# A change to a kernel

A Trainium2 kernel in Tile for eight cores. Each change is traced through the code before it is run; then its result is given, and at the end why.

## The inputs

From the reference program:

~~~python
kernel_name = 'mk_xattn_ffn_d1_seqx_r4_842b16'
~~~

The reference program's inputs, by name, type and shape, before any split over the cores:

~~~text
x: bfloat16 [8, 512, 256]
ctx_1024: bfloat16 [8, 512, 256]
L0_xattn_wq: bfloat16 [256, 256]
L0_xattn_bq: bfloat16 [256]
L0_xattn_wk: bfloat16 [256, 256]
L0_xattn_bk: bfloat16 [256]
L0_xattn_wv: bfloat16 [256, 256]
L0_xattn_bv: bfloat16 [256]
L0_xattn_wo: bfloat16 [256, 256]
L0_xattn_bo: bfloat16 [256]
L0_ffn_Wg: bfloat16 [256, 8]
L0_ffn_bg: bfloat16 [8]
L0_ffn_W1: bfloat16 [8, 256, 512]
L0_ffn_b1: bfloat16 [8, 512]
L0_ffn_W2: bfloat16 [8, 512, 256]
L0_ffn_b2: bfloat16 [8, 256]
~~~

## The kernel

This version passes the check below.

~~~python
import ml_dtypes
import numpy as np
import concourse.bass as bass
import concourse.tile as tile
from concourse import mybir
BF = mybir.dt.bfloat16
F32 = mybir.dt.float32
ACT = mybir.ActivationFunctionType
ALU = mybir.AluOpType
AX = mybir.AxisListType
ET = mybir.EngineType
NH, DH, D, T, E, HID = 16, 16, 256, 512, 8, 512
NC = 4
SAFE = 64.0
def input_shard_spec():
    ax = ("core_a", "core_b", "hbm")
    return {"x": (ax, None, None), "ctx_1024": (ax, None, None)}
def _consts():
    c = np.zeros((128, 128 + 128 + 128), np.float32)
    c[:, :128] = np.eye(128)
    for j in range(4):
        c[32 * j + 16, 128 + 32 * j : 128 + 32 * j + 32] = 1.0
        for g in range(4):
            c[32 * j : 32 * j + 16, 256 + 32 * g + j] = 1.0
    return c.astype(ml_dtypes.bfloat16)
def kernel(tc: tile.TileContext, ins: dict, outs: list) -> None:
    nc = tc.nc
    out = outs[0]
    consts_d = nc.inline_tensor(_consts(), name="kconsts")
    nc.scalar.preload_act_table_set("natural_log_exp_and_others")
    gd = [nc.dram_tensor(f"gdram{c}", [E, 128], BF) for c in range(NC)]
    with (
        tc.sbuf_pool(name="res", bufs=1) as res,
        tc.sbuf_pool(name="pt", bufs=6) as ptp,
        tc.sbuf_pool(name="wk", bufs=2) as wk,
        tc.psum_pool(name="ps", bufs=2) as ps,
        tc.manual_schedule(engines={ET.PE, ET.Activation}),
    ):
        def psS(dt=F32, shape=(128, 2, 512)):
            return ps.tile(list(shape), dt, tag="s", name="s", bufs=3)
        def psM(shape, dt=F32):
            return ps.tile(list(shape), dt, tag="m", name="m", bufs=2)
        x_sb = res.tile([128, 4, D], BF, name="x_sb")
        ctx_sb = res.tile([128, 4, D], BF, name="ctx_sb")
        w_sb = {k: res.tile([128, 2, D], BF, name="w_" + k) for k in "qkvo"}
        cst = res.tile([128, 384], BF, name="cst")
        b1r = res.tile([32, 128], BF, name="b1r")
        bqr = res.tile([4, 128], BF, name="bqr")
        bkr = res.tile([4, 128], BF, name="bkr")
        bv_bc = res.tile([128, D], BF, name="bv_bc")
        bg_bc = res.tile([128, E], BF, name="bg_bc")
        wg_sb = res.tile([128, 2, E], BF, name="wg_sb")
        b2_sb = res.tile([128, D], BF, name="b2_sb")
        w1_sb = res.tile([128, 2 * E, HID], BF, name="w1_sb")
        w2_sb = res.tile([128, 4 * E, D], BF, name="w2_sb")
        wqT = res.tile([128, 2, NH, 32], BF, name="wqT")
        wkT = res.tile([128, 2, NH, 32], BF, name="wkT")
        wvT = res.tile([128, 2, D], BF, name="wvT")
        wop = res.tile([128, 2, NH, 32], BF, name="wop")
        woT = res.tile([128, 4, D], BF, name="woT")
        vaug = res.tile([128, 4, NH, 32], BF, name="vaug")
        qT = res.tile([128, 4, T], BF, name="qT")
        kT = res.tile([128, 4, T], BF, name="kT")
        ident, sel, blk = cst[:, 0:128], cst[:, 128:256], cst[:, 256:384]
        xv = ins["x"][0].rearrange("(t p) d -> p t d", p=128)
        def wload(eng, k):
            eng.dma_start(out=w_sb[k][:], in_=ins["L0_xattn_w" + k].rearrange("(o p) i -> p o i", p=128))
        nc.gpsimd.memset(bqr[:], 0.0)
        nc.gpsimd.memset(bkr[:], 0.0)
        nc.gpsimd.memset(bkr[:].rearrange("g (j d) -> g j d", d=32)[:, :, 16:17], 1.0)
        nc.scalar.dma_start(out=x_sb[:, 0:1, :], in_=xv[:, 0:1, :])
        nc.sync.dma_start(out=cst[:], in_=consts_d[:, :])
        nc.sync.dma_start(out=ctx_sb[:], in_=ins["ctx_1024"][0].rearrange("(t p) d -> p t d", p=128))
        wload(nc.scalar, "k")
        wload(nc.sync, "q")
        nc.gpsimd.dma_start(out=bqr[:].rearrange("g (j d) -> g j d", d=32)[:, :, 0:16], in_=ins["L0_xattn_bq"].rearrange("(g j d) -> g j d", g=4, j=4))
        nc.gpsimd.dma_start(out=bkr[:].rearrange("g (j d) -> g j d", d=32)[:, :, 0:16], in_=ins["L0_xattn_bk"].rearrange("(g j d) -> g j d", g=4, j=4))
        wload(nc.scalar, "v")
        nc.sync.dma_start(out=x_sb[:, 1:4, :], in_=xv[:, 1:4, :])
        nc.gpsimd.dma_start(out=bv_bc[:], in_=ins["L0_xattn_bv"][:].partition_broadcast(128))
        nc.sync.dma_start(out=b1r[:], in_=ins["L0_ffn_b1"].rearrange("e (h p) -> (e h) p", p=128))
        wload(nc.sync, "o")
        nc.gpsimd.dma_start(out=bg_bc[:], in_=ins["L0_ffn_bg"][:].partition_broadcast(128))
        nc.sync.dma_start(out=wg_sb[:], in_=ins["L0_ffn_Wg"].rearrange("(k p) e -> p k e", p=128))
        w1v = ins["L0_ffn_W1"].rearrange("e (k p) h -> p (e k) h", p=128)
        w2v = ins["L0_ffn_W2"].rearrange("e (h p) d -> p (e h) d", p=128)
        for i in range(2):
            nc.sync.dma_start(out=w1_sb[:, 8 * i : 8 * i + 8, :], in_=w1v[:, 8 * i : 8 * i + 8, :])
        for i in range(2):
            nc.sync.dma_start(out=w2_sb[:, 16 * i : 16 * i + 16, :], in_=w2v[:, 16 * i : 16 * i + 16, :])
        cpw = res.tile([128, 8], F32, name="cpw")
        cex = res.tile([128, 8], F32, name="cex")
        iot = res.tile([128, E], F32, name="iot")
        onec = res.tile([128, 1], BF, name="onec")
        gTs = res.tile([128, NC, 128], BF, name="gTs")
        gpad = res.tile([128, NC, 128], BF, name="gpad")
        nc.vector.memset(wkT[:], 0.0)
        nc.vector.memset(cpw[:], -0.5)
        nc.gpsimd.memset(wqT[:], 0.0)
        nc.gpsimd.memset(vaug[:, :, :, 16:32], 1.0)
        nc.gpsimd.memset(wop[:], 0.0)
        nc.gpsimd.memset(cex[:], float(np.e))
        nc.gpsimd.memset(b2_sb[:], 0.0)
        nc.gpsimd.memset(gpad[:], 0.0)
        nc.gpsimd.memset(onec[:], 1.0)
        for e in range(E):
            nc.gpsimd.memset(iot[:, e : e + 1], float(e))
        nc.sync.dma_start(out=b2_sb[0:E, :], in_=ins["L0_ffn_b2"][:, :])
        def ln_rows(src, dst, tg):
            st = wk.tile([128, 6], F32, name="st" + tg)
            mv = wk.tile([128, 2], F32, name="mv" + tg)
            ve = wk.tile([128, 1], F32, name="ve" + tg)
            rs = wk.tile([128, 1], F32, name="rs" + tg)
            nc.vector.bn_stats(out=st[:], in_=src)
            nc.vector.bn_aggr(out=mv[:], in_=st[:])
            nc.vector.tensor_scalar(out=ve[:], in0=mv[:, 1:2], scalar1=1e-5, scalar2=None, op0=ALU.add)
            nc.gpsimd.tensor_tensor(out=rs[:], in0=ve[:], in1=cpw[:, 0:1], op=ALU.pow)
            nc.vector.tensor_scalar(out=dst, in0=src, scalar1=mv[:, 0:1], scalar2=rs[:, 0:1], op0=ALU.subtract, op1=ALU.mult)
        def wtrans(k, dst, eng):
            pt = psM((128, 2, D), BF)
            for kb in range(2):
                for o in range(2):
                    nc.tensor.transpose(pt[:, kb, o * 128 : (o + 1) * 128], w_sb[k][:, o, kb * 128 : (kb + 1) * 128], ident)
            if k in "qk":
                o_ap, i_ap = dst[:, :, :, 0:16], pt[:].rearrange("p k (h d) -> p k h d", d=16)
            else:
                o_ap, i_ap = dst[:], pt[:]
            if eng is nc.scalar:
                nc.scalar.copy(out=o_ap, in_=i_ap)
            else:
                nc.vector.tensor_copy(out=o_ap, in_=i_ap)
        xn = res.tile([128, 4, D], BF, name="xn")
        xnT = res.tile([128, 2, T], BF, name="xnT")
        ctxT = res.tile([128, 2, T], BF, name="ctxT")
        bT = res.tile([128, 40], F32, name="bT")
        wqv = wqT[:].rearrange("p k h d -> p k (h d)")
        wkv = wkT[:].rearrange("p k h d -> p k (h d)")
        def q_trans(c):
            pt = psM((128, 2, 128), BF)
            for k in range(2):
                nc.tensor.transpose(pt[:, k, :], xn[:, c, k * 128 : (k + 1) * 128], ident)
            nc.vector.tensor_copy(out=xnT[:, :, c * 128 : (c + 1) * 128], in_=pt[:])
        def q_proj(c):
            p_ = psM((128, 4, 128))
            for g in range(4):
                for kb in range(2):
                    nc.tensor.matmul(p_[:, g, :], lhsT=wqv[:, kb, g * 128 : (g + 1) * 128], rhs=xnT[:, kb, c * 128 : (c + 1) * 128], start=kb == 0, stop=kb == 1)
            nc.vector.tensor_tensor(
                out=qT[:, :, c * 128 : (c + 1) * 128], in0=p_[:],
                in1=bT[:, 32:36].rearrange("p (g o) -> p g o", o=1).to_broadcast([128, 4, 128]), op=ALU.add,
            )
        def k_proj(g, eng):
            p_ = psM((128, T))
            for kb in range(2):
                nc.tensor.matmul(p_[:], lhsT=wkv[:, kb, g * 128 : (g + 1) * 128], rhs=ctxT[:, kb, :], start=kb == 0, stop=kb == 1)
            if eng is nc.vector:
                nc.vector.tensor_scalar(out=kT[:, g, :], in0=p_[:], scalar1=bT[:, 36 + g : 37 + g], scalar2=None, op0=ALU.add)
            else:
                nc.scalar.activation(out=kT[:, g, :], in_=p_[:], func=ACT.Identity, bias=bT[:, 36 + g : 37 + g])
        def v_proj(t2):
            p_ = psM((128, 2, D))
            for ti in range(2):
                t = 2 * t2 + ti
                for kb in range(2):
                    nc.tensor.matmul(p_[:, ti, :], lhsT=ctxT[:, kb, t * 128 : (t + 1) * 128], rhs=wvT[:, kb, :], start=kb == 0, stop=kb == 1)
            nc.vector.tensor_tensor(
                out=vaug[:, 2 * t2 : 2 * t2 + 2, :, 0:16],
                in0=p_[:].rearrange("p t (h d) -> p t h d", d=16),
                in1=bv_bc[:].rearrange("p (o h d) -> p o h d", o=1, d=16).to_broadcast([128, 2, NH, DH]),
                op=ALU.add,
            )
        def bias_trans():
            bpt = psM((128, 40), BF)
            nc.tensor.transpose(bpt[:, 32:36], bqr[:], ident[0:4, 0:4])
            nc.tensor.transpose(bpt[:, 36:40], bkr[:], ident[0:4, 0:4])
            nc.tensor.transpose(bpt[:, 0:32], b1r[:], ident[0:32, 0:32])
            nc.vector.tensor_copy(out=bT[:], in_=bpt[:])
        def wo_prep():
            for o in range(2):
                pt = psM((128, 4, 128), BF)
                for g in range(4):
                    nc.tensor.transpose(pt[:, g, :], wop[:, o, 4 * g : 4 * g + 4, :].rearrange("p h d -> p (h d)"), ident)
                nc.vector.tensor_copy(out=woT[:, :, o * 128 : (o + 1) * 128], in_=pt[:])
            nc.sync.dma_start(out=woT[16:17, 0, :], in_=ins["L0_xattn_bo"].rearrange("(o d) -> o d", o=1))
        def S(i):
            c, g = divmod(i, 4)
            ss = [psS(), psS()]
            for kb in range(4):
                for j in range(4):
                    nc.tensor.matmul(
                        ss[j // 2][:, j % 2, kb * 128 : (kb + 1) * 128],
                        lhsT=kT[32 * j : 32 * j + 32, g, kb * 128 : (kb + 1) * 128],
                        rhs=qT[32 * j : 32 * j + 32, g, c * 128 : (c + 1) * 128],
                        start=True, stop=True,
                    )
            return ss
        def EXP(s_):
            pt = ptp.tile([128, 2, 4, 128], BF, name="pt")
            nc.scalar.activation(out=pt[:].rearrange("p a b q -> p a (b q)"), in_=s_[:], func=ACT.Exp, scale=0.25)
            return pt
        U = [res.tile([128, 4, 128], BF, name=f"U{c}") for c in range(NC)]
        def PV(i, pts):
            c, g = divmod(i, 4)
            pv = psM((128, 128))
            for kb in range(4):
                for j in range(4):
                    nc.tensor.matmul(
                        pv[32 * j : 32 * j + 32, :], lhsT=vaug[:, kb, 4 * g + j, :], rhs=pts[j // 2][:, j % 2, kb, :],
                        start=kb == 0, stop=kb == 3,
                    )
            nc.vector.tensor_copy(out=U[c][:, g, :], in_=pv[:])
        x1 = [res.tile([128, D], F32, name=f"x1_{c}") for c in range(NC)]
        xn2T = [res.tile([128, 2, 128], BF, name=f"xn2T{c}") for c in range(NC)]
        ha = [res.tile([128, E, 4, 128], BF, name=f"ha{c}") for c in range(NC)]
        G = [res.tile([128, E, 128], BF, name=f"G{c}") for c in range(NC)]
        attnT = [res.tile([128, 4, 128], BF, name=f"attnT{c}") for c in range(NC)]
        xn2 = [res.tile([128, D], BF, name=f"xn2_{c}") for c in range(NC)]
        def ch_sel(c):
            z = psM((128, 512))
            nc.tensor.matmul(z[:], lhsT=sel, rhs=U[c][:].rearrange("p g q -> p (g q)"), start=True, stop=True)
            rz = wk.tile([128, 512], BF, name="rz")
            with nc.allow_low_precision("softmax scale"):
                nc.vector.reciprocal(out=rz[:], in_=z[:])
            nc.vector.tensor_tensor(out=attnT[c][:].rearrange("p g q -> p (g q)"), in0=U[c][:].rearrange("p g q -> p (g q)"), in1=rz[:], op=ALU.mult)
        def ch_out(c):
            p_ = psM((128, D))
            for g in range(4):
                nc.tensor.matmul(p_[:], lhsT=attnT[c][:, g, :], rhs=woT[:, g, :], start=g == 0, stop=g == 3)
            nc.vector.tensor_tensor(out=x1[c][:], in0=p_[:], in1=x_sb[:, c, :], op=ALU.add)
            ln_rows(x1[c][:], xn2[c][:], "2")
        def ch_tr(c):
            pt = psM((128, 2, 128), BF)
            for k in range(2):
                nc.tensor.transpose(pt[:, k, :], xn2[c][:, k * 128 : (k + 1) * 128], ident)
            nc.vector.tensor_copy(out=xn2T[c][:], in_=pt[:])
        def ch_lg(c):
            lg = psM((128, E))
            for kb in range(2):
                nc.tensor.matmul(lg[:], lhsT=xn2T[c][:, kb, :], rhs=wg_sb[:, kb, :], start=kb == 0, stop=kb == 1)
            z = wk.tile([128, E], F32, name="z")
            nc.vector.tensor_tensor(out=z[:], in0=lg[:], in1=bg_bc[:], op=ALU.add)
            m8 = wk.tile([128, 8], F32, name="m8")
            ix = wk.tile([128, 8], mybir.dt.uint32, name="ix")
            nc.vector.max(out=m8[:], in_=z[:])
            nc.vector.max_index(out=ix[:], in_max=m8[:], in_values=z[:])
            P = nc.gpsimd
            zs = wk.tile([128, E], F32, name="zs")
            P.tensor_scalar(out=zs[:], in0=z[:], scalar1=m8[:, 0:1], scalar2=0.2, op0=ALU.subtract, op1=ALU.mult)
            pr = wk.tile([128, E], F32, name="pr")
            P.tensor_tensor(out=pr[:], in0=cex[:], in1=zs[:], op=ALU.pow)
            ixf = wk.tile([128, 2], F32, name="ixf")
            P.tensor_copy(out=ixf[:], in_=ix[:, 0:2])
            mk = wk.tile([128, E], F32, name="mk")
            mk2 = wk.tile([128, E], F32, name="mk2")
            P.tensor_scalar(out=mk[:], in0=iot[:], scalar1=ixf[:, 0:1], scalar2=None, op0=ALU.is_equal)
            P.tensor_scalar(out=mk2[:], in0=iot[:], scalar1=ixf[:, 1:2], scalar2=None, op0=ALU.is_equal)
            P.tensor_tensor(out=mk[:], in0=mk[:], in1=mk2[:], op=ALU.add)
            ssum = wk.tile([128, 1], F32, name="ssum")
            nc.vector.tensor_reduce(out=ssum[:], in_=pr[:], axis=AX.X, op=ALU.add)
            pm = wk.tile([128, E], F32, name="pm")
            P.tensor_tensor(out=pm[:], in0=pr[:], in1=mk[:], op=ALU.mult)
            den = wk.tile([128, 1], F32, name="den")
            nc.vector.tensor_reduce(out=den[:], in_=pm[:], axis=AX.X, op=ALU.add)
            nc.vector.scalar_tensor_tensor(out=den[:], in0=ssum[:], scalar=1e-9, in1=den[:], op0=ALU.mult, op1=ALU.add)
            nc.vector.reciprocal(out=den[:], in_=den[:])
            nc.vector.tensor_scalar(out=gpad[:, c, 0:E], in0=pm[:], scalar1=den[:, 0:1], scalar2=None, op0=ALU.mult)
        def ch_gt(c):
            gp = psM((128, 128), BF)
            nc.tensor.transpose(gp[:], gpad[:, c, :], ident)
            nc.vector.tensor_copy(out=gTs[:, c, :], in_=gp[:])
            nc.sync.dma_start(out=gd[c][:, :], in_=gTs[0:E, c, :])
            nc.sync.dma_start(out=G[c][:], in_=gd[c][:, :].partition_broadcast(128))
        def w1_unit(c, e, pool):
            hp = pool((128, 4, 128)) if pool is psM else psS()[:, 0, :].rearrange("p (h q) -> p h q", h=4)
            for hb in range(4):
                for kb in range(2):
                    nc.tensor.matmul(hp[:, hb, :], lhsT=w1_sb[:, 2 * e + kb, hb * 128 : (hb + 1) * 128], rhs=xn2T[c][:, kb, :], start=kb == 0, stop=kb == 1)
            nc.vector.tensor_tensor(
                out=ha[c][:, e], in0=hp[:] if pool is psM else hp,
                in1=bT[:, 4 * e : 4 * e + 4].rearrange("p (h o) -> p h o", o=1).to_broadcast([128, 4, 128]), op=ALU.add,
            )
        sq = res.tile([128, 2, 4, T], BF, name="sq")
        def guard_sq():
            nc.gpsimd.tensor_tensor(out=sq[:, 1], in0=kT[:], in1=kT[:], op=ALU.mult)
            nc.gpsimd.tensor_tensor(out=sq[:, 0], in0=qT[:], in1=qT[:], op=ALU.mult)
        mxt = res.tile([128, 2], F32, name="mxt")
        def guard_n2(i):
            n2 = psM((128, T))
            for g in range(4):
                nc.tensor.matmul(n2[32 * g : 32 * g + 32, :], lhsT=blk[:, 32 * g : 32 * g + 32], rhs=sq[:, i, g, :], start=True, stop=True)
            nc.vector.tensor_reduce(out=mxt[:, i : i + 1], in_=n2[:], axis=AX.X, op=ALU.max)
        fi = res.tile([1, 1], mybir.dt.int32, name="fi")
        def guard_flag():
            fl = res.tile([128, 1], BF, name="fl")
            nc.vector.tensor_scalar(out=fl[:], in0=mxt[:, 0:1], scalar1=mxt[:, 1:2], scalar2=float((4 * SAFE) ** 2), op0=ALU.mult, op1=ALU.is_gt)
            fp = psM((1, 1))
            nc.tensor.matmul(fp[:], lhsT=fl[:], rhs=onec[:], start=True, stop=True)
            nc.vector.tensor_copy(out=fi[:], in_=fp[:])
        wtrans("k", wkT, nc.scalar)
        for t2 in range(2):
            pt = psS(BF, (128, 2, 256))
            for k in range(2):
                for b in range(2):
                    nc.tensor.transpose(pt[:, k, b * 128 : (b + 1) * 128], ctx_sb[:, 2 * t2 + b, k * 128 : (k + 1) * 128], ident)
            if t2 == 0:
                nc.scalar.copy(out=ctxT[:, :, 0:256], in_=pt[:])
            else:
                nc.vector.tensor_copy(out=ctxT[:, :, 256:512], in_=pt[:])
        ln_rows(x_sb[:, 0, :], xn[:, 0, :], "1")
        wtrans("q", wqT, nc.scalar)
        bias_trans()
        q_trans(0)
        k_proj(0, nc.scalar)
        q_proj(0)
        nxt = S(0)
        wtrans("v", wvT, nc.vector)
        k_proj(1, nc.vector)
        for c in range(1, 4):
            ln_rows(x_sb[:, c, :], xn[:, c, :], "1")
        nc.gpsimd.tensor_copy(out=wop[:, :, :, 0:16], in_=w_sb["o"][:].rearrange("p o (h d) -> p o h d", d=16))
        body = {}
        def at(i, *fs):
            body.setdefault(i, []).extend(fs)
        at(0, lambda: v_proj(0), lambda: v_proj(1), lambda: k_proj(2, nc.vector))
        at(1, lambda: k_proj(3, nc.vector), lambda: q_trans(1))
        at(2, lambda: q_proj(1), lambda: q_trans(2))
        at(3, lambda: q_proj(2), lambda: q_trans(3), lambda: q_proj(3))
        at(4, lambda: wo_prep())
        at(6, lambda: guard_n2(1))
        at(9, lambda: guard_n2(0))
        at(10, lambda: guard_flag())
        spec = []
        def att(i, *fs):
            spec.append((i, fs))
        for c in range(3):
            b = 4 * c + 4
            att(b, lambda c=c: ch_sel(c))
            att(b + 1, lambda c=c: ch_out(c))
            att(b + 3, lambda c=c: ch_tr(c), lambda c=c: ch_lg(c))
            att(b + 5, lambda c=c: ch_gt(c))
        w1s = {}
        order = [(c, e) for c in range(4) for e in range(8)]
        n_in = 0
        for b in range(7, 16):
            w1s[b] = order[n_in : n_in + 2]
            n_in += 2
        def attention(nxt, fillers):
            prev = None
            for i in range(16):
                p0 = EXP(nxt[0])
                n2 = S(i + 1) if i < 15 else None
                p1 = EXP(nxt[1])
                w = list(w1s.get(i, []))
                if prev is not None:
                    PV(i - 1, prev)
                if fillers:
                    for f in body.get(i, []):
                        f()
                if w and i % 4 == 0:
                    w1_unit(*w.pop(0), psM)
                for b, fs in spec:
                    if b == i:
                        for f in fs:
                            f()
                for ce in w:
                    w1_unit(*ce, psM)
                if i == 4 and fillers:
                    guard_sq()
                prev, nxt = (p0, p1), n2
            PV(15, prev)
        attention(nxt, True)
        flag = nc.values_load(fi[0:1, 0:1], min_val=0, max_val=128)
        with tc.If(flag > 0):
            mneg = res.tile([128, 4, 4, 4], F32, name="mneg")
            mnb = res.tile([128, 4, 4, 4], BF, name="mnb")
            for qb in range(4):
                for g in range(4):
                    for j in range(4):
                        p_ = psM((128, T))
                        nc.tensor.matmul(
                            p_[:], lhsT=qT[32 * j : 32 * j + 32, g, qb * 128 : (qb + 1) * 128],
                            rhs=kT[32 * j : 32 * j + 32, g, :], start=True, stop=True,
                        )
                        nc.vector.tensor_reduce(out=mneg[:, qb, j, g : g + 1], in_=p_[:], axis=AX.X, op=ALU.max)
            nc.vector.tensor_scalar(out=mnb[:], in0=mneg[:], scalar1=-1.0, scalar2=None, op0=ALU.mult)
            for j in range(4):
                p_ = psM((4, T), BF)
                for qb in range(4):
                    nc.tensor.transpose(p_[:, qb * 128 : (qb + 1) * 128], mnb[:, qb, j, :], ident)
                mT = wk.tile([4, T], BF, name="mT")
                nc.vector.tensor_copy(out=mT[:], in_=p_[:])
                for g in range(4):
                    nc.sync.dma_start(out=qT[32 * j + 16 : 32 * j + 17, g, :], in_=mT[g : g + 1, :])
            attention(S(0), False)
        rest = order[n_in:]
        done = 0
        rg = [list(range(8))]
        every = [res.tile([128, 8, D], BF, name=f"every{c}") for c in range(NC)]
        mine = [res.tile([128, D], BF, name=f"mine{c}") for c in range(NC)]
        def gelu(c, e2):
            hT = ptp.tile([128, 2, 4, 128], BF, name="hT")
            nc.scalar.activation(out=hT[:].rearrange("p a b q -> p (a b q)"), in_=ha[c][:, 2 * e2 : 2 * e2 + 2].rearrange("p a b q -> p (a b q)"), func=ACT.Gelu)
            hg = ptp.tile([128, 2, 4, 128], BF, name="hg")
            for a in range(2):
                eng = nc.gpsimd if (a == 1 and e2 % 4 != 3) else nc.vector
                eng.tensor_tensor(
                    out=hg[:, a], in0=hT[:, a],
                    in1=G[c][:, 2 * e2 + a, :].rearrange("p (o q) -> p o q", o=1).to_broadcast([128, 4, 128]), op=ALU.mult,
                )
            return hg
        ys = {}
        def w2(c, e2, hg):
            if e2 == 0:
                ys[c] = psS()[:, 0, 0:D]
                nc.tensor.matmul(ys[c], lhsT=gTs[:, c, :], rhs=b2_sb[:], start=True, stop=False)
            for a in range(2):
                for hb in range(4):
                    nc.tensor.matmul(ys[c], lhsT=hg[:, a, hb, :], rhs=w2_sb[:, 4 * (2 * e2 + a) + hb, :], start=False, stop=(e2 == 3 and a == 1 and hb == 3))
        def fin(c):
            nc.vector.tensor_tensor(out=mine[c][:], in0=ys[c], in1=x1[c][:], op=ALU.add)
            with tc.collective(replica_groups=rg, shared_outs=[every[c][:]], sems=1) as cc:
                (recv,) = cc.sems
                inc = cc.remote_dma_broadcast_einops(every[c][:], mine[c][:], remote_sem=recv, repeat="R p f -> S p R f")
                cc.wait_inc(recv, inc, acquire=[every[c][:]])
            nc.sync.dma_start(out=out[:, c * 128 : (c + 1) * 128, :].rearrange("r p d -> p r d"), in_=every[c][:])
        hgs = {(c, e2): gelu(c, e2) for c in range(2) for e2 in range(0)}
        rest2 = [x for x in rest if x[0] == 2]
        rest3 = [x for x in rest if x[0] == 3]
        w1_unit(*rest2[0], psM)
        ch_sel(3)
        for ce in rest2[1:2]:
            w1_unit(*ce, psM)
        ch_out(3)
        for ce in rest2[2:6]:
            w1_unit(*ce, psM)
        ch_tr(3)
        ch_lg(3)
        seq = [(c, e2) for c in range(NC) for e2 in range(4)]
        r3 = list(rest3)
        for n, (c, e2) in enumerate(seq):
            hg = gelu(c, e2)
            w2(c, e2, hg)
            if n == 2:
                ch_gt(2)
            if n >= 1 and r3:
                w1_unit(*r3.pop(0), psM)
            if n == 4:
                ch_gt(3)
            if e2 == 3:
                fin(c)
~~~

## The check

Each version is built for the chip and then run in the instruction-level simulator with its race detector on. The run must end, and the outputs must be finite and agree with the reference within bounds. A version can fail by a data race, a semaphore race, a deadlock, NaN or inf, wrong values, a read of memory that it has not written, or a refusal by the build. The simulator fills memory that was never written with NaN and refuses most reads of bytes that still belong to an earlier tile. Tile gives a tile its slot at its first write; tiles of one tag take their slots in the order in which the code first writes them, while other ready work may be reordered; a deadlock over slots is found when the kernel is built.

## Change 1, to the kernel above

~~~diff
--- before.py
+++ after.py
@@ -16,12 +16,11 @@
     ax = ("core_a", "core_b", "hbm")
     return {"x": (ax, None, None), "ctx_1024": (ax, None, None)}
 def _consts():
-    c = np.zeros((128, 128 + 128 + 128), np.float32)
+    c = np.zeros((128, 128 + 128), np.float32)
     c[:, :128] = np.eye(128)
     for j in range(4):
-        c[32 * j + 16, 128 + 32 * j : 128 + 32 * j + 32] = 1.0
         for g in range(4):
-            c[32 * j : 32 * j + 16, 256 + 32 * g + j] = 1.0
+            c[32 * j : 32 * j + 16, 128 + 32 * g + j] = 1.0
     return c.astype(ml_dtypes.bfloat16)
 def kernel(tc: tile.TileContext, ins: dict, outs: list) -> None:
     nc = tc.nc
@@ -34,7 +33,7 @@
         tc.sbuf_pool(name="pt", bufs=6) as ptp,
         tc.sbuf_pool(name="wk", bufs=2) as wk,
         tc.psum_pool(name="ps", bufs=2) as ps,
-        tc.manual_schedule(engines={ET.PE, ET.Activation}),
+        tc.manual_schedule(engines={ET.PE, ET.Activation, ET.DVE, ET.Pool}),
     ):
         def psS(dt=F32, shape=(128, 2, 512)):
             return ps.tile(list(shape), dt, tag="s", name="s", bufs=3)
@@ -43,7 +42,7 @@
         x_sb = res.tile([128, 4, D], BF, name="x_sb")
         ctx_sb = res.tile([128, 4, D], BF, name="ctx_sb")
         w_sb = {k: res.tile([128, 2, D], BF, name="w_" + k) for k in "qkvo"}
-        cst = res.tile([128, 384], BF, name="cst")
+        cst = res.tile([128, 256], BF, name="cst")
         b1r = res.tile([32, 128], BF, name="b1r")
         bqr = res.tile([4, 128], BF, name="bqr")
         bkr = res.tile([4, 128], BF, name="bkr")
@@ -56,12 +55,12 @@
         wqT = res.tile([128, 2, NH, 32], BF, name="wqT")
         wkT = res.tile([128, 2, NH, 32], BF, name="wkT")
         wvT = res.tile([128, 2, D], BF, name="wvT")
-        wop = res.tile([128, 2, NH, 32], BF, name="wop")
-        woT = res.tile([128, 4, D], BF, name="woT")
+        woT = res.tile([128, 2, D], BF, name="woT")
+        bo_bc = res.tile([128, D], BF, name="bo_bc")
         vaug = res.tile([128, 4, NH, 32], BF, name="vaug")
         qT = res.tile([128, 4, T], BF, name="qT")
         kT = res.tile([128, 4, T], BF, name="kT")
-        ident, sel, blk = cst[:, 0:128], cst[:, 128:256], cst[:, 256:384]
+        ident, blk = cst[:, 0:128], cst[:, 128:256]
         xv = ins["x"][0].rearrange("(t p) d -> p t d", p=128)
         def wload(eng, k):
             eng.dma_start(out=w_sb[k][:], in_=ins["L0_xattn_w" + k].rearrange("(o p) i -> p o i", p=128))
@@ -80,6 +79,7 @@
         nc.gpsimd.dma_start(out=bv_bc[:], in_=ins["L0_xattn_bv"][:].partition_broadcast(128))
         nc.sync.dma_start(out=b1r[:], in_=ins["L0_ffn_b1"].rearrange("e (h p) -> (e h) p", p=128))
         wload(nc.sync, "o")
+        nc.gpsimd.dma_start(out=bo_bc[:], in_=ins["L0_xattn_bo"][:].partition_broadcast(128))
         nc.gpsimd.dma_start(out=bg_bc[:], in_=ins["L0_ffn_bg"][:].partition_broadcast(128))
         nc.sync.dma_start(out=wg_sb[:], in_=ins["L0_ffn_Wg"].rearrange("(k p) e -> p k e", p=128))
         w1v = ins["L0_ffn_W1"].rearrange("e (k p) h -> p (e k) h", p=128)
@@ -95,59 +95,68 @@
         gTs = res.tile([128, NC, 128], BF, name="gTs")
         gpad = res.tile([128, NC, 128], BF, name="gpad")
         nc.vector.memset(wkT[:], 0.0)
-        nc.vector.memset(cpw[:], -0.5)
-        nc.gpsimd.memset(wqT[:], 0.0)
+        nc.vector.memset(wqT[:], 0.0)
+        nc.vector.memset(b2_sb[:], 0.0)
         nc.gpsimd.memset(vaug[:, :, :, 16:32], 1.0)
-        nc.gpsimd.memset(wop[:], 0.0)
+        nc.gpsimd.memset(cpw[:], -0.5)
         nc.gpsimd.memset(cex[:], float(np.e))
-        nc.gpsimd.memset(b2_sb[:], 0.0)
         nc.gpsimd.memset(gpad[:], 0.0)
         nc.gpsimd.memset(onec[:], 1.0)
         for e in range(E):
             nc.gpsimd.memset(iot[:, e : e + 1], float(e))
         nc.sync.dma_start(out=b2_sb[0:E, :], in_=ins["L0_ffn_b2"][:, :])
-        def ln_rows(src, dst, tg):
-            st = wk.tile([128, 6], F32, name="st" + tg)
-            mv = wk.tile([128, 2], F32, name="mv" + tg)
-            ve = wk.tile([128, 1], F32, name="ve" + tg)
-            rs = wk.tile([128, 1], F32, name="rs" + tg)
-            nc.vector.bn_stats(out=st[:], in_=src)
-            nc.vector.bn_aggr(out=mv[:], in_=st[:])
-            nc.vector.tensor_scalar(out=ve[:], in0=mv[:, 1:2], scalar1=1e-5, scalar2=None, op0=ALU.add)
-            nc.gpsimd.tensor_tensor(out=rs[:], in0=ve[:], in1=cpw[:, 0:1], op=ALU.pow)
-            nc.vector.tensor_scalar(out=dst, in0=src, scalar1=mv[:, 0:1], scalar2=rs[:, 0:1], op0=ALU.subtract, op1=ALU.mult)
+        xn = res.tile([128, 4, D], BF, name="xn")
+        xnT = res.tile([128, 2, T], BF, name="xnT")
+        ctxT = res.tile([128, 2, T], BF, name="ctxT")
+        bT = res.tile([128, 40], F32, name="bT")
+        xb = res.tile([128, 4, D], F32, name="xb")
+        wqv = wqT[:].rearrange("p k h d -> p k (h d)")
+        wkv = wkT[:].rearrange("p k h d -> p k (h d)")
+        def evac(eng, o, i):
+            if eng is nc.scalar:
+                nc.scalar.copy(out=o, in_=i)
+            else:
+                nc.vector.tensor_copy(out=o, in_=i)
+        def ln1(lo, hi):
+            n = hi - lo
+            st = wk.tile([128, n, 6], F32, name=f"st1_{lo}")
+            mv = wk.tile([128, n, 2], F32, name=f"mv1_{lo}")
+            ve = wk.tile([128, n], F32, name=f"ve1_{lo}")
+            rs = wk.tile([128, n], F32, name=f"rs1_{lo}")
+            for b in range(n):
+                nc.vector.bn_stats(out=st[:, b, :], in_=x_sb[:, lo + b, :])
+            for b in range(n):
+                nc.vector.bn_aggr(out=mv[:, b, :], in_=st[:, b, :])
+            nc.vector.tensor_scalar(out=ve[:], in0=mv[:, :, 1], scalar1=1e-5, scalar2=None, op0=ALU.add)
+            nc.scalar.activation(out=rs[:], in_=ve[:], func=ACT.Ln)
+            nc.scalar.activation(out=rs[:], in_=rs[:], func=ACT.Exp, scale=-0.5)
+            def apply():
+                for b in range(n):
+                    nc.vector.tensor_scalar(out=xn[:, lo + b, :], in0=x_sb[:, lo + b, :], scalar1=mv[:, b, 0:1], scalar2=rs[:, b : b + 1], op0=ALU.subtract, op1=ALU.mult)
+            return apply
         def wtrans(k, dst, eng):
             pt = psM((128, 2, D), BF)
             for kb in range(2):
                 for o in range(2):
                     nc.tensor.transpose(pt[:, kb, o * 128 : (o + 1) * 128], w_sb[k][:, o, kb * 128 : (kb + 1) * 128], ident)
             if k in "qk":
-                o_ap, i_ap = dst[:, :, :, 0:16], pt[:].rearrange("p k (h d) -> p k h d", d=16)
+                evac(eng, dst[:, :, :, 0:16], pt[:].rearrange("p k (h d) -> p k h d", d=16))
             else:
-                o_ap, i_ap = dst[:], pt[:]
-            if eng is nc.scalar:
-                nc.scalar.copy(out=o_ap, in_=i_ap)
-            else:
-                nc.vector.tensor_copy(out=o_ap, in_=i_ap)
-        xn = res.tile([128, 4, D], BF, name="xn")
-        xnT = res.tile([128, 2, T], BF, name="xnT")
-        ctxT = res.tile([128, 2, T], BF, name="ctxT")
-        bT = res.tile([128, 40], F32, name="bT")
-        wqv = wqT[:].rearrange("p k h d -> p k (h d)")
-        wkv = wkT[:].rearrange("p k h d -> p k (h d)")
+                evac(eng, dst[:], pt[:])
         def q_trans(c):
             pt = psM((128, 2, 128), BF)
             for k in range(2):
                 nc.tensor.transpose(pt[:, k, :], xn[:, c, k * 128 : (k + 1) * 128], ident)
             nc.vector.tensor_copy(out=xnT[:, :, c * 128 : (c + 1) * 128], in_=pt[:])
-        def q_proj(c):
-            p_ = psM((128, 4, 128))
-            for g in range(4):
+        def q_proj(c, gs=(0, 1, 2, 3)):
+            n = len(gs)
+            p_ = psM((128, n, 128))
+            for i, g in enumerate(gs):
                 for kb in range(2):
-                    nc.tensor.matmul(p_[:, g, :], lhsT=wqv[:, kb, g * 128 : (g + 1) * 128], rhs=xnT[:, kb, c * 128 : (c + 1) * 128], start=kb == 0, stop=kb == 1)
+                    nc.tensor.matmul(p_[:, i, :], lhsT=wqv[:, kb, g * 128 : (g + 1) * 128], rhs=xnT[:, kb, c * 128 : (c + 1) * 128], start=kb == 0, stop=kb == 1)
             nc.vector.tensor_tensor(
-                out=qT[:, :, c * 128 : (c + 1) * 128], in0=p_[:],
-                in1=bT[:, 32:36].rearrange("p (g o) -> p g o", o=1).to_broadcast([128, 4, 128]), op=ALU.add,
+                out=qT[:, gs[0] : gs[0] + n, c * 128 : (c + 1) * 128], in0=p_[:],
+                in1=bT[:, 32 + gs[0] : 32 + gs[0] + n].rearrange("p (g o) -> p g o", o=1).to_broadcast([128, n, 128]), op=ALU.add,
             )
         def k_proj(g, eng):
             p_ = psM((128, T))
@@ -175,13 +184,6 @@
             nc.tensor.transpose(bpt[:, 36:40], bkr[:], ident[0:4, 0:4])
             nc.tensor.transpose(bpt[:, 0:32], b1r[:], ident[0:32, 0:32])
             nc.vector.tensor_copy(out=bT[:], in_=bpt[:])
-        def wo_prep():
-            for o in range(2):
-                pt = psM((128, 4, 128), BF)
-                for g in range(4):
-                    nc.tensor.transpose(pt[:, g, :], wop[:, o, 4 * g : 4 * g + 4, :].rearrange("p h d -> p (h d)"), ident)
-                nc.vector.tensor_copy(out=woT[:, :, o * 128 : (o + 1) * 128], in_=pt[:])
-            nc.sync.dma_start(out=woT[16:17, 0, :], in_=ins["L0_xattn_bo"].rearrange("(o d) -> o d", o=1))
         def S(i):
             c, g = divmod(i, 4)
             ss = [psS(), psS()]
@@ -209,25 +211,47 @@
                         start=kb == 0, stop=kb == 3,
                     )
             nc.vector.tensor_copy(out=U[c][:, g, :], in_=pv[:])
-        x1 = [res.tile([128, D], F32, name=f"x1_{c}") for c in range(NC)]
-        xn2T = [res.tile([128, 2, 128], BF, name=f"xn2T{c}") for c in range(NC)]
-        ha = [res.tile([128, E, 4, 128], BF, name=f"ha{c}") for c in range(NC)]
-        G = [res.tile([128, E, 128], BF, name=f"G{c}") for c in range(NC)]
-        attnT = [res.tile([128, 4, 128], BF, name=f"attnT{c}") for c in range(NC)]
-        xn2 = [res.tile([128, D], BF, name=f"xn2_{c}") for c in range(NC)]
-        def ch_sel(c):
-            z = psM((128, 512))
-            nc.tensor.matmul(z[:], lhsT=sel, rhs=U[c][:].rearrange("p g q -> p (g q)"), start=True, stop=True)
-            rz = wk.tile([128, 512], BF, name="rz")
-            with nc.allow_low_precision("softmax scale"):
-                nc.vector.reciprocal(out=rz[:], in_=z[:])
-            nc.vector.tensor_tensor(out=attnT[c][:].rearrange("p g q -> p (g q)"), in0=U[c][:].rearrange("p g q -> p (g q)"), in1=rz[:], op=ALU.mult)
+        def tiles(shape, dt, nm):
+            return [res.tile(shape, dt, name=f"{nm}{c}") for c in range(NC)]
+        x1 = tiles([128, D], F32, "x1_")
+        xn2T = tiles([128, 2, 128], BF, "xn2T")
+        ha = tiles([128, E, 4, 128], BF, "ha")
+        G = tiles([128, E, 128], BF, "G")
+        attn = tiles([128, D], BF, "attn")
+        attnT = tiles([128, 2, 128], BF, "attnT")
+        xn2 = tiles([128, D], BF, "xn2_")
+        pmT = tiles([128, E], F32, "pm")
+        prT = tiles([128, E], F32, "pr")
+        dens = tiles([128, 4], F32, "den")
+        def ch_nat(c):
+            un = psM((128, 4, 4, 32), BF)
+            for g in range(4):
+                nc.tensor.transpose(un[:, g].rearrange("p j d -> p (j d)"), U[c][:, g, :], ident)
+            rc = wk.tile([128, 4, 4], F32, name="rc")
+            nc.vector.reciprocal(out=rc[:], in_=un[:, :, :, 16])
+            nc.vector.tensor_tensor(
+                out=attn[c][:].rearrange("p (g j d) -> p g j d", g=4, d=16), in0=un[:, :, :, 0:16],
+                in1=rc[:].rearrange("p g (j o) -> p g j o", o=1).to_broadcast([128, 4, 4, 16]), op=ALU.mult,
+            )
+        def ch_at(c):
+            pt = psM((128, 2, 128), BF)
+            for k in range(2):
+                nc.tensor.transpose(pt[:, k, :], attn[c][:, k * 128 : (k + 1) * 128], ident)
+            nc.vector.tensor_copy(out=attnT[c][:], in_=pt[:])
         def ch_out(c):
             p_ = psM((128, D))
-            for g in range(4):
-                nc.tensor.matmul(p_[:], lhsT=attnT[c][:, g, :], rhs=woT[:, g, :], start=g == 0, stop=g == 3)
-            nc.vector.tensor_tensor(out=x1[c][:], in0=p_[:], in1=x_sb[:, c, :], op=ALU.add)
-            ln_rows(x1[c][:], xn2[c][:], "2")
+            for k in range(2):
+                nc.tensor.matmul(p_[:], lhsT=attnT[c][:, k, :], rhs=woT[:, k, :], start=k == 0, stop=k == 1)
+            nc.vector.tensor_tensor(out=x1[c][:], in0=p_[:], in1=xb[:, c, :], op=ALU.add)
+            st = wk.tile([128, 6], F32, name="st2")
+            mv = wk.tile([128, 2], F32, name="mv2")
+            ve = wk.tile([128, 1], F32, name="ve2")
+            rs = wk.tile([128, 1], F32, name="rs2")
+            nc.vector.bn_stats(out=st[:], in_=x1[c][:])
+            nc.vector.bn_aggr(out=mv[:], in_=st[:])
+            nc.gpsimd.tensor_scalar(out=ve[:], in0=mv[:, 1:2], scalar1=1e-5, scalar2=None, op0=ALU.add)
+            nc.gpsimd.tensor_tensor(out=rs[:], in0=ve[:], in1=cpw[:, 0:1], op=ALU.pow)
+            nc.gpsimd.tensor_scalar(out=xn2[c][:], in0=x1[c][:], scalar1=mv[:, 0:1], scalar2=rs[:, 0:1], op0=ALU.subtract, op1=ALU.mult)
         def ch_tr(c):
             pt = psM((128, 2, 128), BF)
             for k in range(2):
@@ -246,7 +270,7 @@
             P = nc.gpsimd
             zs = wk.tile([128, E], F32, name="zs")
             P.tensor_scalar(out=zs[:], in0=z[:], scalar1=m8[:, 0:1], scalar2=0.2, op0=ALU.subtract, op1=ALU.mult)
-            pr = wk.tile([128, E], F32, name="pr")
+            pr = prT[c]
             P.tensor_tensor(out=pr[:], in0=cex[:], in1=zs[:], op=ALU.pow)
             ixf = wk.tile([128, 2], F32, name="ixf")
             P.tensor_copy(out=ixf[:], in_=ix[:, 0:2])
@@ -255,89 +279,99 @@
             P.tensor_scalar(out=mk[:], in0=iot[:], scalar1=ixf[:, 0:1], scalar2=None, op0=ALU.is_equal)
             P.tensor_scalar(out=mk2[:], in0=iot[:], scalar1=ixf[:, 1:2], scalar2=None, op0=ALU.is_equal)
             P.tensor_tensor(out=mk[:], in0=mk[:], in1=mk2[:], op=ALU.add)
-            ssum = wk.tile([128, 1], F32, name="ssum")
-            nc.vector.tensor_reduce(out=ssum[:], in_=pr[:], axis=AX.X, op=ALU.add)
-            pm = wk.tile([128, E], F32, name="pm")
-            P.tensor_tensor(out=pm[:], in0=pr[:], in1=mk[:], op=ALU.mult)
-            den = wk.tile([128, 1], F32, name="den")
-            nc.vector.tensor_reduce(out=den[:], in_=pm[:], axis=AX.X, op=ALU.add)
-            nc.vector.scalar_tensor_tensor(out=den[:], in0=ssum[:], scalar=1e-9, in1=den[:], op0=ALU.mult, op1=ALU.add)
-            nc.vector.reciprocal(out=den[:], in_=den[:])
-            nc.vector.tensor_scalar(out=gpad[:, c, 0:E], in0=pm[:], scalar1=den[:, 0:1], scalar2=None, op0=ALU.mult)
+            P.tensor_tensor(out=pmT[c][:], in0=pr[:], in1=mk[:], op=ALU.mult)
+            def gates():
+                d = dens[c]
+                nc.vector.tensor_reduce(out=d[:, 0:1], in_=pr[:], axis=AX.X, op=ALU.add)
+                nc.vector.tensor_reduce(out=d[:, 1:2], in_=pmT[c][:], axis=AX.X, op=ALU.add)
+                nc.vector.scalar_tensor_tensor(out=d[:, 2:3], in0=d[:, 0:1], scalar=1e-9, in1=d[:, 1:2], op0=ALU.mult, op1=ALU.add)
+                nc.vector.reciprocal(out=d[:, 3:4], in_=d[:, 2:3])
+                nc.gpsimd.tensor_scalar(out=gpad[:, c, 0:E], in0=pmT[c][:], scalar1=d[:, 3:4], scalar2=None, op0=ALU.mult)
+            return gates
         def ch_gt(c):
             gp = psM((128, 128), BF)
             nc.tensor.transpose(gp[:], gpad[:, c, :], ident)
             nc.vector.tensor_copy(out=gTs[:, c, :], in_=gp[:])
             nc.sync.dma_start(out=gd[c][:, :], in_=gTs[0:E, c, :])
             nc.sync.dma_start(out=G[c][:], in_=gd[c][:, :].partition_broadcast(128))
-        def w1_unit(c, e, pool):
-            hp = pool((128, 4, 128)) if pool is psM else psS()[:, 0, :].rearrange("p (h q) -> p h q", h=4)
+        def w1_unit(c, e):
+            hp = psM((128, 4, 128))
             for hb in range(4):
                 for kb in range(2):
                     nc.tensor.matmul(hp[:, hb, :], lhsT=w1_sb[:, 2 * e + kb, hb * 128 : (hb + 1) * 128], rhs=xn2T[c][:, kb, :], start=kb == 0, stop=kb == 1)
             nc.vector.tensor_tensor(
-                out=ha[c][:, e], in0=hp[:] if pool is psM else hp,
+                out=ha[c][:, e], in0=hp[:],
                 in1=bT[:, 4 * e : 4 * e + 4].rearrange("p (h o) -> p h o", o=1).to_broadcast([128, 4, 128]), op=ALU.add,
             )
         sq = res.tile([128, 2, 4, T], BF, name="sq")
-        def guard_sq():
-            nc.gpsimd.tensor_tensor(out=sq[:, 1], in0=kT[:], in1=kT[:], op=ALU.mult)
-            nc.gpsimd.tensor_tensor(out=sq[:, 0], in0=qT[:], in1=qT[:], op=ALU.mult)
         mxt = res.tile([128, 2], F32, name="mxt")
+        fi = res.tile([1, 1], mybir.dt.int32, name="fi")
+        def guard_sqk(g):
+            nc.gpsimd.tensor_tensor(out=sq[:, 1, g, :], in0=kT[:, g, :], in1=kT[:, g, :], op=ALU.mult)
+        def guard_sqq(c):
+            s_ = slice(c * 128, c * 128 + 128)
+            nc.gpsimd.tensor_tensor(out=sq[:, 0, :, s_], in0=qT[:, :, s_], in1=qT[:, :, s_], op=ALU.mult)
         def guard_n2(i):
             n2 = psM((128, T))
             for g in range(4):
                 nc.tensor.matmul(n2[32 * g : 32 * g + 32, :], lhsT=blk[:, 32 * g : 32 * g + 32], rhs=sq[:, i, g, :], start=True, stop=True)
             nc.vector.tensor_reduce(out=mxt[:, i : i + 1], in_=n2[:], axis=AX.X, op=ALU.max)
-        fi = res.tile([1, 1], mybir.dt.int32, name="fi")
         def guard_flag():
             fl = res.tile([128, 1], BF, name="fl")
             nc.vector.tensor_scalar(out=fl[:], in0=mxt[:, 0:1], scalar1=mxt[:, 1:2], scalar2=float((4 * SAFE) ** 2), op0=ALU.mult, op1=ALU.is_gt)
             fp = psM((1, 1))
             nc.tensor.matmul(fp[:], lhsT=fl[:], rhs=onec[:], start=True, stop=True)
             nc.vector.tensor_copy(out=fi[:], in_=fp[:])
-        wtrans("k", wkT, nc.scalar)
+        ap0 = ln1(0, 1)
         for t2 in range(2):
             pt = psS(BF, (128, 2, 256))
             for k in range(2):
                 for b in range(2):
                     nc.tensor.transpose(pt[:, k, b * 128 : (b + 1) * 128], ctx_sb[:, 2 * t2 + b, k * 128 : (k + 1) * 128], ident)
             if t2 == 0:
-                nc.scalar.copy(out=ctxT[:, :, 0:256], in_=pt[:])
+                evac(nc.scalar, ctxT[:, :, 0:256], pt[:])
             else:
-                nc.vector.tensor_copy(out=ctxT[:, :, 256:512], in_=pt[:])
-        ln_rows(x_sb[:, 0, :], xn[:, 0, :], "1")
-        wtrans("q", wqT, nc.scalar)
+                ap0()
+                evac(nc.vector, ctxT[:, :, 256:512], pt[:])
+        wtrans("k", wkT, nc.scalar)
+        q_trans(0)
+        wtrans("q", wqT, nc.vector)
         bias_trans()
-        q_trans(0)
         k_proj(0, nc.scalar)
-        q_proj(0)
+        q_proj(0, (0,))
         nxt = S(0)
+        k_proj(1, nc.scalar)
+        q_proj(0, (1, 2, 3))
+        ap1 = ln1(1, 4)
         wtrans("v", wvT, nc.vector)
-        k_proj(1, nc.vector)
-        for c in range(1, 4):
-            ln_rows(x_sb[:, c, :], xn[:, c, :], "1")
-        nc.gpsimd.tensor_copy(out=wop[:, :, :, 0:16], in_=w_sb["o"][:].rearrange("p o (h d) -> p o h d", d=16))
         body = {}
         def at(i, *fs):
             body.setdefault(i, []).extend(fs)
-        at(0, lambda: v_proj(0), lambda: v_proj(1), lambda: k_proj(2, nc.vector))
-        at(1, lambda: k_proj(3, nc.vector), lambda: q_trans(1))
-        at(2, lambda: q_proj(1), lambda: q_trans(2))
-        at(3, lambda: q_proj(2), lambda: q_trans(3), lambda: q_proj(3))
-        at(4, lambda: wo_prep())
-        at(6, lambda: guard_n2(1))
-        at(9, lambda: guard_n2(0))
-        at(10, lambda: guard_flag())
-        spec = []
-        def att(i, *fs):
-            spec.append((i, fs))
+        at(0, lambda: v_proj(0), lambda: v_proj(1), lambda: k_proj(2, nc.vector), lambda: guard_sqk(0), lambda: guard_sqk(1))
+        at(1, ap1, lambda: k_proj(3, nc.vector), lambda: guard_sqk(2), lambda: guard_sqk(3), lambda: guard_sqq(0))
+        at(2, lambda: q_trans(1), lambda: q_trans(2), lambda: q_proj(1))
+        at(2, lambda: nc.gpsimd.tensor_tensor(out=xb[:], in0=x_sb[:], in1=bo_bc[:].rearrange("p (o d) -> p o d", o=1).to_broadcast([128, 4, D]), op=ALU.add))
+        at(3, lambda: q_trans(3), lambda: q_proj(2), lambda: q_proj(3), lambda: guard_sqq(1), lambda: guard_sqq(2))
+        at(4, lambda: guard_n2(1), lambda: wtrans("o", woT, nc.vector))
+        at(6, lambda: guard_sqq(3))
+        at(8, lambda: guard_n2(0))
+        at(9, lambda: guard_flag())
+        gfn = {}
+        def lg_(c):
+            gfn[c] = ch_lg(c)
+        chain = {}
+        def ch(b, pos, f):
+            chain.setdefault(b, ([], [], []))[pos].append(f)
         for c in range(3):
             b = 4 * c + 4
-            att(b, lambda c=c: ch_sel(c))
-            att(b + 1, lambda c=c: ch_out(c))
-            att(b + 3, lambda c=c: ch_tr(c), lambda c=c: ch_lg(c))
-            att(b + 5, lambda c=c: ch_gt(c))
+            ch(b, 1, lambda c=c: ch_nat(c))
+            ch(b + 1, 0, lambda c=c: ch_at(c))
+            ch(b + 1, 1, lambda c=c: ch_out(c))
+            ch(b + 2, 2, lambda c=c: ch_tr(c))
+            ch(b + 3, 0, lambda c=c: lg_(c))
+            if c < 2:
+                ch(b + 5, 0, lambda c=c: gfn[c]())
+                ch(b + 6, 0, lambda c=c: ch_gt(c))
         w1s = {}
         order = [(c, e) for c in range(4) for e in range(8)]
         n_in = 0
@@ -350,24 +384,26 @@
                 p0 = EXP(nxt[0])
                 n2 = S(i + 1) if i < 15 else None
                 p1 = EXP(nxt[1])
-                w = list(w1s.get(i, []))
                 if prev is not None:
                     PV(i - 1, prev)
+                w = list(w1s.get(i, []))
+                pos = chain.get(i, ([], [], []))
+                for f in pos[0]:
+                    f()
+                if w:
+                    w1_unit(*w[0])
+                for f in pos[1]:
+                    f()
+                if w:
+                    w1_unit(*w[1])
+                for f in pos[2]:
+                    f()
                 if fillers:
                     for f in body.get(i, []):
                         f()
-                if w and i % 4 == 0:
-                    w1_unit(*w.pop(0), psM)
-                for b, fs in spec:
-                    if b == i:
-                        for f in fs:
-                            f()
-                for ce in w:
-                    w1_unit(*ce, psM)
-                if i == 4 and fillers:
-                    guard_sq()
                 prev, nxt = (p0, p1), n2
             PV(15, prev)
+            ch_nat(3)
         attention(nxt, True)
         flag = nc.values_load(fi[0:1, 0:1], min_val=0, max_val=128)
         with tc.If(flag > 0):
@@ -392,24 +428,27 @@
                 for g in range(4):
                     nc.sync.dma_start(out=qT[32 * j + 16 : 32 * j + 17, g, :], in_=mT[g : g + 1, :])
             attention(S(0), False)
-        rest = order[n_in:]
-        done = 0
         rg = [list(range(8))]
         every = [res.tile([128, 8, D], BF, name=f"every{c}") for c in range(NC)]
         mine = [res.tile([128, D], BF, name=f"mine{c}") for c in range(NC)]
+        seq = [(c, e2) for c in range(NC) for e2 in range(4)]
+        hgs, hts, ys = {}, {}, {}
         def gelu(c, e2):
             hT = ptp.tile([128, 2, 4, 128], BF, name="hT")
             nc.scalar.activation(out=hT[:].rearrange("p a b q -> p (a b q)"), in_=ha[c][:, 2 * e2 : 2 * e2 + 2].rearrange("p a b q -> p (a b q)"), func=ACT.Gelu)
+            hts[c, e2] = hT
+        def gmul(c, e2):
+            hT = hts[c, e2]
             hg = ptp.tile([128, 2, 4, 128], BF, name="hg")
             for a in range(2):
-                eng = nc.gpsimd if (a == 1 and e2 % 4 != 3) else nc.vector
+                eng = nc.gpsimd if (a == 1 and e2 != 3) else nc.vector
                 eng.tensor_tensor(
                     out=hg[:, a], in0=hT[:, a],
                     in1=G[c][:, 2 * e2 + a, :].rearrange("p (o q) -> p o q", o=1).to_broadcast([128, 4, 128]), op=ALU.mult,
                 )
-            return hg
-        ys = {}
-        def w2(c, e2, hg):
+            hgs[c, e2] = hg
+        def w2(c, e2):
+            hg = hgs[c, e2]
             if e2 == 0:
                 ys[c] = psS()[:, 0, 0:D]
                 nc.tensor.matmul(ys[c], lhsT=gTs[:, c, :], rhs=b2_sb[:], start=True, stop=False)
@@ -423,28 +462,36 @@
                 inc = cc.remote_dma_broadcast_einops(every[c][:], mine[c][:], remote_sem=recv, repeat="R p f -> S p R f")
                 cc.wait_inc(recv, inc, acquire=[every[c][:]])
             nc.sync.dma_start(out=out[:, c * 128 : (c + 1) * 128, :].rearrange("r p d -> p r d"), in_=every[c][:])
-        hgs = {(c, e2): gelu(c, e2) for c in range(2) for e2 in range(0)}
-        rest2 = [x for x in rest if x[0] == 2]
-        rest3 = [x for x in rest if x[0] == 3]
-        w1_unit(*rest2[0], psM)
-        ch_sel(3)
-        for ce in rest2[1:2]:
-            w1_unit(*ce, psM)
+        rest = order[n_in:]
+        r2 = [x for x in rest if x[0] == 2]
+        r3 = [x for x in rest if x[0] == 3]
+        for n in range(3):
+            gelu(*seq[n])
+        w1_unit(*r2.pop(0))
+        gfn[2]()
+        ch_at(3)
+        w1_unit(*r2.pop(0))
         ch_out(3)
-        for ce in rest2[2:6]:
-            w1_unit(*ce, psM)
+        w1_unit(*r2.pop(0))
+        ch_gt(2)
+        gmul(*seq[0])
+        w1_unit(*r2.pop(0))
         ch_tr(3)
-        ch_lg(3)
-        seq = [(c, e2) for c in range(NC) for e2 in range(4)]
-        r3 = list(rest3)
+        gmul(*seq[1])
+        w1_unit(*r2.pop(0))
+        lg_(3)
+        w1_unit(*r2.pop(0))
         for n, (c, e2) in enumerate(seq):
-            hg = gelu(c, e2)
-            w2(c, e2, hg)
-            if n == 2:
-                ch_gt(2)
-            if n >= 1 and r3:
-                w1_unit(*r3.pop(0), psM)
-            if n == 4:
+            if n + 3 < 16:
+                gelu(*seq[n + 3])
+            if n + 2 < 16:
+                gmul(*seq[n + 2])
+            w2(c, e2)
+            if n == 1:
+                gfn[3]()
+            if r3 and n >= 1:
+                w1_unit(*r3.pop(0))
+            if n == 3:
                 ch_gt(3)
             if e2 == 3:
                 fin(c)
~~~

### Trace

1. Hunks in order.
- `_consts` shrinks to 256 columns; `cst` and `blk` follow; `sel` goes.
- `manual_schedule` adds `ET.DVE` and `ET.Pool`.
- `wop` goes, `woT` becomes `[128, 2, D]`, `bo_bc` and `xb` appear; memsets move between DVE and Pool.
- `ln_rows` becomes `ln1` (ACT Ln/Exp) with a delayed `apply`; `evac` is factored out; `q_proj` takes `gs`.
- `ch_sel` becomes `ch_nat` plus `ch_at`; `ch_out` is rewritten; `ch_lg` returns `gates`; `pm`, `pr`, `den` move to `res`.
- `guard_sq` splits per group and per chunk; the startup is reordered; `body` and `chain` are re-indexed.
- `attention` ends with `ch_nat(3)`; the tail pipelines `gelu`, `gmul`, `w2`.

2. Constants. `c[32 * j : 32 * j + 16, 128 + 32 * g + j] = 1.0` reaches column 128+96+3 = 227, below 256. `ident, blk = cst[:, 0:128], cst[:, 128:256]` fits. The names `sel`, `wop`, `ln_rows` and `wo_prep` have no remaining use, and no `w1_unit` call passes a pool.

3. Space per partition. Removed: `cst` 256, `wop` 2048, `woT` 1024, `rz` 2 × 1024, a total of 5376 bytes. Added: `bo_bc` 512, `xb` 4096, `prT`/`pmT`/`dens` about 320, small statistics and `rc`. `attn` plus `attnT` is 4 × (512 + 512), equal to the old 4 × 1024. Growth is nil or negative. PSUM stays three two-bank "s" slots plus two "m" slots, eight banks.

4. Does any in-order engine wait for a later instruction, now that four are manual? It is enough here that every operand is written earlier in the emitted order, and every slot's old readers are emitted before the new first write. Startup: DVE issues statistics for `x_sb` block 0, ACT issues Ln then Exp, and `ap0()` comes on DVE after both. `q_trans(0)` reads `xn` block 0 after `ap0()`. ACT's context copy follows Exp, whose chain needs only the `x_sb` DMA and DVE. No back edge.

5. "m" slots: each helper allocates one tile and emits its reader before returning. `ch_nat` has its reciprocal and multiply right behind the four transposes. Tile k+2 therefore always finds the reader of tile k already emitted.

6. "s" slots: context tiles take 0 and 1, S(0) takes slot 2 and the first context tile's slot. At i=0, `p0 = EXP(nxt[0])` precedes S(1), whose first tile needs the second context tile's copy and whose second tile needs EXP(nxt[0]). Both are emitted. At i=8 the same alternation holds. In the tail, one `ys[c]` is allocated at e2=0 and read by `fin(c)` at e2=3, before the next. No cycle.

7. Attention inputs. S(0) needs g=0 only: `q_proj(0, (0,))` and `k_proj(0, ...)`. S(1) at i=0 needs g=1: `k_proj(1, nc.scalar)` and `q_proj(0, (1, 2, 3))`, both emitted. The latter writes `qT[:, 1:4]` with `bT[:, 33:36]`, the matching columns. S(2) at i=1 uses `k_proj(2)` from body 0; S(3) at i=2 uses body 1; S(4) at i=3 uses `q_proj(1)` from body 2, with `ap1` in body 1. S(8) and S(12) use body 3. PV(0) at i=1 uses `vaug` from body 0.

8. `ln1` shapes: `mv[:, :, 1]` is [128, n], as is `ve`. Ln then Exp with scale −0.5 gives (var+eps)^(−1/2). The input is at least 1e-5, so it is finite. The Trainium skill's ScalarE page says one set, `natural_log_exp_and_others`, holds both functions, and that set is preloaded. `mv` and `rs` keep their slots until `apply`; names differ by `lo`, and each is allocated once.

9. `ch_nat`: `U[c][:, g, :]` is [(j d), q], so its transpose lands as [q, (j d)] at `un[:, g]`. The tile is 512 bf16, 1024 bytes, inside one bank, with even unit-step runs, so paired transpose writes land properly. `un[:, :, :, 16]` is the softmax sum, since `vaug[:, :, :, 16:32]` is 1. The Trainium skill's PSUM page permits VectorE reads of any dtype at element alignment. Only one input of the multiply is PSUM; `rc` is SBUF and F32, so the dropped low-precision guard is not needed for it.

10. Layout of the projection. `attn` column is g·64 + j·16 + d, head 4g+j, as in the unpadded projection. `wtrans("o", woT, nc.vector)` puts w_o[out, in] at partition in−128·kb, column out. `ch_out` contracts two K=128 blocks over that. The bias now enters through `xb = x + bo`, and the old `woT` row DMA is removed together with its only reader. `woT` is written at i=4 and `xb` at i=2; `ch_out(0)` is at i=5.

11. Does Pool touch PSUM? `ch_out` gives it `mv`, `ve`, `x1`, `xn2`; `gates` gives `pmT`, `dens`, `gpad`; the guards give `kT`, `qT`, `sq`. All are SBUF. `cpw` and `gpad` are set by Pool memsets before use; `wqT` and `b2_sb` by DVE before the copy and the row DMA.

12. Guard. `sq[:, 1]` is filled in bodies 0 and 1, read at 4. `sq[:, 0]` gets c=0 at 1, c=1 and 2 at 3, c=3 at 6, read at 8. The flag is at 9. Complete.

13. Chain for c=0: nat at 4 after PV(3), at/out at 5, tr at 6, lg at 7, gates at 9, gt at 10. `w1s[7]` reads `xn2T[0]` after 6. For c=1, `w1s[11]` follows tr at 10. For c=2, `w1s[15]` follows tr at 14, and lg is at 15. Gates for c=2 come after the `If`. Would the closure made inside the `If` hold a scoped tile? It captures `prT[c]`, `pmT[c]`, `dens[c]`, all from `res`, and `prT[c]` and `pmT[c]` are written on both paths.

14. Tail. `order[18:]` leaves six c=2 units, and six pops empty `r2`. `r3` empties over n=1..8; `gelu(3, 0)` is seq[12], issued at n=9. `gfn[3]` at n=1, `ch_gt(3)` at n=3, first `G[3]` read in `gmul` at n=10. `ch_gt(2)` precedes seq[8]. `w2` at n uses `hgs` from n−2. At n=0, seq[0] and seq[1] are already multiplied, seq[2] has its gelu. Live `hT` and `hg` stay well under six.

15. `fin` is unchanged, but Pool order is now fixed. Could waits on Pool form a ring across cores? All eight cores run the same order, and sending chunk c needs only emitted work of chunks up to c and earlier fillers. Which engine holds the builder's waits is not printed. Nothing printed closes a cycle.

16. Forecast: no fault followed to a failure. The riskiest new access is the `ch_nat` strided PSUM read, closed by the transposes emitted just before it into the same tile and the ones in `vaug`. The remaining doubt is the builder's treatment of a collective with Pool in manual order. The version is expected to pass.

Verdict before the run: it passes the check (chance of passing: 79 in 100).

### Result

The version passed the check.

## Why change 1 passed

A near version read memory that it had not written, or went out of bounds:

~~~text
concourse.bass_interp.WorkerFailure: Worker process crashed during simulation: 1 (exit code 1), 2 (exit code 1), 3 (exit code 1), 4 (exit code 1), 5 (exit code 1), 6 (exit code 1), 7 (exit code 1), 8 (exit code 1)
Worker 1 raised RuntimeError: Attempt to read data for sbuf tensor vaug_130 (id: 27) accessed memory that's partially uninitialized
(The other workers' errors are in this exception's `raised`, and on stderr.)
~~~

From that version to this one:

~~~diff
--- before.py
+++ after.py
@@ -222,4 +222,5 @@
         xn2 = tiles([128, D], BF, "xn2_")
         pmT = tiles([128, E], F32, "pm")
+        prT = tiles([128, E], F32, "pr")
         dens = tiles([128, 4], F32, "den")
         def ch_nat(c):
@@ -270,5 +271,5 @@
             zs = wk.tile([128, E], F32, name="zs")
             P.tensor_scalar(out=zs[:], in0=z[:], scalar1=m8[:, 0:1], scalar2=0.2, op0=ALU.subtract, op1=ALU.mult)
-            pr = wk.tile([128, E], F32, name="pr")
+            pr = prT[c]
             P.tensor_tensor(out=pr[:], in0=cex[:], in1=zs[:], op=ALU.pow)
             ixf = wk.tile([128, 2], F32, name="ixf")
@@ -347,6 +348,6 @@
         def at(i, *fs):
             body.setdefault(i, []).extend(fs)
-        at(0, lambda: v_proj(0), lambda: k_proj(2, nc.vector), lambda: guard_sqk(0), lambda: guard_sqk(1))
-        at(1, lambda: v_proj(1), ap1, lambda: k_proj(3, nc.vector), lambda: guard_sqk(2), lambda: guard_sqk(3), lambda: guard_sqq(0))
+        at(0, lambda: v_proj(0), lambda: v_proj(1), lambda: k_proj(2, nc.vector), lambda: guard_sqk(0), lambda: guard_sqk(1))
+        at(1, ap1, lambda: k_proj(3, nc.vector), lambda: guard_sqk(2), lambda: guard_sqk(3), lambda: guard_sqq(0))
         at(2, lambda: q_trans(1), lambda: q_trans(2), lambda: q_proj(1))
         at(2, lambda: nc.gpsimd.tensor_tensor(out=xb[:], in0=x_sb[:], in1=bo_bc[:].rearrange("p (o d) -> p o d", o=1).to_broadcast([128, 4, D]), op=ALU.add))
@@ -428,5 +429,4 @@
                     nc.sync.dma_start(out=qT[32 * j + 16 : 32 * j + 17, g, :], in_=mT[g : g + 1, :])
             attention(S(0), False)
-            gfn[2]()
         rg = [list(range(8))]
         every = [res.tile([128, 8, D], BF, name=f"every{c}") for c in range(NC)]
~~~

The change was most exposed at `vaug`. In `attention`, pass i=1 runs `PV(i - 1, prev)` before `body.get(i, [])`, and PV(0) loops `kb` over 0 to 3, so it reads all four context blocks of `vaug`. Columns 16 to 31 come from `nc.gpsimd.memset(vaug[:, :, :, 16:32], 1.0)`; columns 0 to 15 come only from `v_proj`, two blocks per call. The passing version keeps `at(0, lambda: v_proj(0), lambda: v_proj(1), ...)`, so both calls precede PV(0) in program order.

The near version had `at(1, lambda: v_proj(1), ap1, ...)`: blocks 2 and 3 were written in the code after PV(0) had read them. Tile derives a read-after-write dependency only from a write that comes earlier in the code, so PV(0) took blocks whose first sixteen columns were unwritten. The message names `vaug` and "partially uninitialized", which fits; it does not print the reading instruction, but only `PV` reads `vaug`, and every later `PV` call comes after `v_proj(1)`, so the read is PV(0)'s.

The other differences, `prT[c]` in place of a `wk` tile and `gfn[2]()` no longer called inside the `If`, belong to a different place. For c=0 and c=1, `gates` reads `pr` two passes after `lg_`, before the next chunk's `lg_`; for c=2 it reads it after the `If`, whose own `attention` call runs `lg_` again. The `res` tile per chunk keeps those bytes. Whether the old form failed by itself is not run.

On a chip. No chip run of this version is shown, and a pass in the simulator leaves that open.

The trace in hindsight. The forecast was right. Step 7 decided it, with "PV(0) at i=1 uses `vaug` from body 0": both `v_proj` calls stand there, covering blocks 0 to 3. Step 13 closed the second changed place by noting that `prT[c]` comes from `res`.

Step 14 holds in "`r3` empties over n=1..8; `gelu(3, 0)` is seq[12], issued at n=9": eight units are popped over n=1 to 8, and the gelu of seq[12] is issued at n=9. 

Step 15 left open where the collective's wait runs. `cc.wait_inc` as called here only declares that the semaphore will gain a count and itself holds no engine; this core's later accesses of `every[c]` wait for it. Step 16's doubt about the collective under manual Pool order is settled for the simulator.

To carry over. When producer calls are spread over the passes of a software-pipelined loop, check for each pass whether the consumer is written before or after that pass's fillers, and that every block it reads was produced by then.
